# A change to a kernel

A Trainium2 kernel in Tile. Each change is traced through the code before it is run; then its result is given, and at the end why.

## The kernel

This version passes the check below. Parts that the changes do not touch are left out, as marked.

~~~python
from contextlib import ExitStack
import numpy as np
import concourse.bass as bass
import concourse.tile as tile
from concourse import mybir
from concourse.masks import make_identity
F32 = mybir.dt.float32
F32R = mybir.dt.float32r
BF16 = mybir.dt.bfloat16
I16 = mybir.dt.int16
I32 = mybir.dt.int32
AF = mybir.ActivationFunctionType
# ... lines 13 to 16 left out
B, N, D, H, DH = 8, 512, 320, 20, 16
M, C = 64, 192
FF = 1280
P = 128
NT = N // P
NG = H // 4
SC = DH ** -0.5
EPS = 1e-5
KT = ((0, 0), (1, 1), (0, 3), (1, 4), (3, 0), (4, 1), (2, 2), (5, 2))
# ... lines 26 to 49 stand in the diff
    def consts(self, ctx):
        tc, nc = self.tc, self.nc
        self.cp = cp = ctx.enter_context(tc.tile_pool(name="cp", bufs=1))
        self.dr = ctx.enter_context(tc.tile_pool(name="dr", bufs=1, space=DRAM))
        self.dr2 = ctx.enter_context(tc.tile_pool(name="dr2", bufs=2, space=DRAM))
        self.ident = cp.tile([P, P], F32, name="ident")
        make_identity(nc, self.ident)
        self.mask8 = cp.tile([P, 8], F32, name="mask8")
        self.dma(self.mask8, self.i["mask8"])
        self.one_row = cp.tile([8, P], F32, name="one_row")
        nc.vector.memset(self.one_row, 1.0)
        vecs = ["L0_xattn_n1_g", "L0_xattn_n1_b", "L0_xattn_n2_g", "L0_xattn_n2_b", "L0_xattn_n3_g", "L0_xattn_n3_b",
# ... lines 62 to 74 stand in the diff
        for t in range(3):
            pt = self.pst("dn")
            if t < 2:
                nc.tensor.transpose(pt[:, :nv], rows[:, t * P:(t + 1) * P], self.ident[:nv, :nv])
                nc.vector.tensor_copy(self.vt[:, t, :], pt[:, :nv])
            else:
                nc.tensor.transpose(pt[:, :nv], rows[:, 256:384], self.ident[:nv, :nv])
                nc.vector.tensor_copy(self.vt[:64, t, :], pt[:64, :nv])
                nc.vector.tensor_copy(self.vt[64:, t, :], pt[:64, :nv])
    def dma(self, dst, src):
        if dst.dtype == F32R:
            dst = dst.bitcast(F32)
        if src.dtype == F32R:
            src = src.bitcast(F32)
        self.nc.sync.dma_start(dst, src)
    def psum(self, ctx, **bufs):
        self.ps = ctx.enter_context(self.tc.tile_pool(name="ps", bufs=1, space=PSUM))
        self.pb = bufs
    def pst(self, tag):
        n, w = self.pb[tag]
        return self.ps.tile([P, 512 * w], F32, tag=tag, name=tag, bufs=n)
# ... lines 96 to 105 left out
    def split(self, dst, raw, gname, pieces):
        nc = self.nc
        for s, n, d in pieces:
            for t in range(3):
                hi, lo, src = dst[:, t, d:d + n], dst[:, 3 + t, d:d + n], raw[:, t, s:s + n]
                if gname is None:
                    nc.scalar.copy(hi, src)
                    nc.vector.tensor_tensor(lo, src, hi.bitcast(F32), ALU.subtract)
                else:
                    g = self.vec(gname, t)
                    nc.scalar.activation(hi, src, AF.Copy, scale=g)
                    nc.vector.scalar_tensor_tensor(lo, src, g, hi.bitcast(F32), ALU.mult, ALU.subtract)
# ... lines 118 to 126 left out
        pt = self.pst("dn")
# ... lines 128 to 133 left out
    def dense_t(self, ps, w, c0, m, x):
        for k, (wi, xi) in enumerate(KT):
            self.nc.tensor.matmul(ps[:m, :], w[:, wi, c0:c0 + m], x[:, xi, :], start=k == 0, stop=k == 7)
            if k % 2:
                yield 432
    def dense_n(self, ps, w, c0, x, t):
        for k, (wi, xi) in enumerate(KT):
            self.nc.tensor.matmul(ps[:, :D], x[:, xi, t * P:(t + 1) * P], w[:, wi, c0:c0 + D], start=k == 0, stop=k == 7)
            if k % 4 == 3:
                yield 544
    def layer_norm(self, xts, x):
        nc, wk = self.nc, self.wk
        st = wk.tile([P, NT, 6], F32, tag="ln_st", name="ln_st")
        mv = wk.tile([P, NT, 2], F32, tag="ln_mv", name="ln_mv")
        for t in range(NT):
            nc.vector.bn_stats(st[:, t, :], xts[t])
            nc.vector.bn_aggr(mv[:, t, :], st[:, t, :])
        ve = wk.tile([P, NT], F32, tag="ln_ve", name="ln_ve")
        y = wk.tile([P, NT], F32, tag="ln_y", name="ln_y")
        u = wk.tile([P, NT], F32, tag="ln_u", name="ln_u")
        nc.vector.tensor_scalar(ve, mv[:, :, 1], EPS, None, ALU.add)
        nc.vector.tensor_scalar(u.bitcast(I32), ve.bitcast(I32), 1, None, ALU.logical_shift_right)
        nc.vector.tensor_scalar(y.bitcast(I32), u.bitcast(I32), -1.0, float(0x5f3759df), ALU.mult, ALU.add)
        for _ in range(3):
            nc.vector.scalar_tensor_tensor(u, y, -0.5, y, ALU.mult, ALU.mult)
            nc.vector.tensor_tensor(u, u, ve, ALU.mult)
            nc.vector.scalar_tensor_tensor(y, u, 1.5, y, ALU.add, ALU.mult)
        mn = wk.tile([P, NT], F32, tag="ln_mn", name="ln_mn")
        nc.vector.tensor_scalar(mn, mv[:, :, 0], -1.0, None, ALU.mult)
        ns = []
        for t in range(NT):
            n = wk.tile([P, D + 64], F32, tag="ln_n", name="ln_n", bufs=4)
# ... lines 166 to 172 stand in the diff
                ts = slice(t * P, (t + 1) * P)
                if k < 2:
                    nc.tensor.transpose(pt[:, ts], ns[t][:, k * P:(k + 1) * P], self.ident)
                else:
                    nc.tensor.transpose(pt[:, ts], ns[t][:, 256:384], self.ident)
            nc.scalar.copy(x[:, k, :], pt)
            if k < 2:
                nc.vector.tensor_tensor(x[:, 3 + k, :], pt, x[:, k, :].bitcast(F32), ALU.subtract)
            else:
                nc.vector.tensor_tensor(x[64:, 2, :], pt[64:], x[64:, 2, :].bitcast(F32), ALU.subtract)
            yield 900
# ... lines 184 to 188 left out
    def load_x(self, src, b):
        x = self.wk.tile([P, NT, D], F32, tag="xin", name="xin", bufs=self.xbufs)
        self.dma(x, src[b].rearrange("(t p) d -> p t d", p=P))
        return [x[:, t, :] for t in range(NT)]
# ... lines 193 to 216 left out
    def layer0_attention(self, ctx0):
        tc, nc, nb = self.tc, self.nc, self.nb
        i = self.i
        with ExitStack() as ctx:
            self.cur = w = ctx.enter_context(tc.tile_pool(name="a0w", bufs=1))
            self.psum(ctx, dn=(2, 1), sm=(2, 1), st=(2, 1), av=(2, 1))
# ... lines 223 to 236 left out
            with ExitStack() as c2:
                self.wk = c2.enter_context(tc.tile_pool(name="a0p", bufs=2))
                pc = self.pst("dn")
                for k, nm in enumerate(("q1", "k1")):
# ... lines 241 to 282 left out
            with ExitStack() as c2:
                fp = c2.enter_context(tc.tile_pool(name="fill", bufs=1))
                zr = fp.tile([20, DH, N], F32, name="zr")
                nc.gpsimd.memset(zr, 0.0)
                for z in qd + q2d:
                    self.dma(z.rearrange("j p r s n -> (j p) r s n")[:, :, 3, :], zr)
# ... lines 289 to 306 stand in the diff
                nc.gpsimd.memset(v[64:128, :, 48:49], 1.0)
            for v in vaug:
                nc.gpsimd.memset(v, 1.0)
            self.wk = wk = ctx.enter_context(tc.tile_pool(name="a0k", bufs=2))
            self.xbufs = 1
            hd, weighed = {}, set()
            def head(b):
                xts = self.load_x(i["x"], b)
                X = wk.tile([P, 5, N], F32R, tag="Xh", name="Xh", bufs=1)
                yield from self.layer_norm(xts, X)
                for mt in range(5):
                    pt = self.pst("dn")
                    yield from self.dense_t(pt, wqk, mt * P, P, X)
                    hl = wk.tile([P, 2, N], F32R, tag="hl", name="hl")
                    nc.scalar.activation(hl[:, 0, :], pt, AF.Identity, bias=cqk[:, mt:mt + 1])
                    nc.vector.scalar_tensor_tensor(hl[:, 1, :], pt, cqk[:, mt:mt + 1], hl[:, 0, :].bitcast(F32), ALU.add, ALU.subtract)
                    if mt < 4:
                        self.put_stack((qd, kd)[mt % 2][b % 2], mt % 2, hl, 8 * (mt // 2), 0, 8)
                    else:
                        self.put_stack(qd[b % 2], 0, hl, 16, 0, 4)
                        self.put_stack(kd[b % 2], 1, hl, 16, 64, 4)
                while b >= 2 and b - 2 not in weighed:
                    yield 300
                va = vaug[b % 2]
                for t in range(NT):
                    pt = self.pst("dn")
                    yield from self.dense_n(pt, wv, 0, X, t)
                    nc.vector.tensor_tensor(va[:, t, 0:340].rearrange("p (h s) -> p h s", s=17)[:, :, 0:16],
                                            pt[:, :D].rearrange("p (h s) -> p h s", s=16),
                                            cv.rearrange("p (h s) -> p h s", s=16), ALU.add)
                hd[b] = va
            def stacks(b, g):
                k = (b * NG + g) % SB
                qs, ks = qst[k], kst[k]
                self.dma(qs, qd[b % 2][2 * g:2 * g + 2].rearrange("j p r s n -> (p r s) j n"))
                self.dma(ks, kd[b % 2][2 * g:2 * g + 2].rearrange("j p r s n -> (p r s) j n"))
                return qs, ks
            def maxes(b, g, qs, ks):
                mg = wk.tile([P, 16], F32, tag="mg", name="mg")
                for j in range(2):
                    for t in range(NT):
                        for p in range(2):
                            o = 64 * p
                            sm = self.pst("sm")
                            nc.tensor.matmul(sm, qs[o:o + 64, j, t * P:(t + 1) * P], ks[o:o + 64, j, :], start=True, stop=True)
                            cc = 8 * p + 4 * j + t
                            nc.vector.tensor_reduce(mg[:, cc:cc + 1], sm, AX.X, ALU.max, negate=True)
                            yield
                pt = self.pst("dn")
                nc.tensor.transpose(pt[:16, :P], mg, self.ident)
                mT = wk.tile([16, P], F32R, tag="mT", name="mT")
                nc.scalar.copy(mT, pt[:16, :P])
                for p in range(2):
                    self.dma(qs[64 * p + 3:64 * p + 4, :, :], mT[8 * p:8 * p + 8, :])
# ... lines 361 to 389 stand in the diff
            def tail(b, ud):
                XA = wk.tile([P, 5, N], F32R, tag="Xt", name="XA")
                yield from self.normalise(ud, XA)
                x1 = []
                xall = wk.tile([P, NT, D], F32, tag="xr", name="xr", bufs=1)
                self.dma(xall, i["x"][b].rearrange("(t p) d -> p t d", p=P))
                for t in range(NT):
                    xr = xall[:, t, :]
                    nc.gpsimd.tensor_tensor(xr, xr, bo, ALU.add)
                    pt = self.pst("dn")
                    yield from self.dense_n(pt, wo, 0, XA, t)
                    nc.vector.tensor_tensor(xr, pt[:, :D], xr, ALU.add)
                    x1.append(xr)
                if self.stop == "attn0":
                    for t in range(NT):
                        self.dma(self.out[b, t * P:(t + 1) * P, :], x1[t])
                    return
                X = wk.tile([P, 5, N], F32R, tag="Xt", name="X")
                yield from self.layer_norm(x1, X)
                for t in range(NT):
                    nc.gpsimd.tensor_tensor(x1[t], x1[t], bo2, ALU.add)
                kb = slice(b * M, (b + 1) * M)
                k2v = k2d.rearrange("(j p r) l n -> p l r j n", p=2, r=16)
                for p in range(2):
                    o = 64 * p
                    for s, l in ((0, 0), (1, 0), (2, 1)):
                        self.dma(k2st[o + s:o + 64:4, :, o:o + 64], k2v[p, l, :, :, kb])
# ... lines 417 to 420 left out
                m2 = wk.tile([P, NG, 2, 2, NT], F32, tag="m2", name="m2")
                for k in range(3):
# ... lines 423 to 425 left out
                    yield from self.dense_t(pt, wq2, k * P, m, X)
                    hl = wk.tile([P, 2, N], F32R, tag="hl", name="hl")
                    nc.scalar.activation(hl[:m, 0, :], pt[:m], AF.Identity, bias=cq2[:m, k:k + 1])
                    nc.vector.scalar_tensor_tensor(hl[:m, 1, :], pt[:m], cq2[:m, k:k + 1], hl[:m, 0, :].bitcast(F32), ALU.add, ALU.subtract)
                    self.put_stack(q2d[b % 2], 0, hl, 8 * k, 0, nh)
                    kbd = wk.tile([P, 8, M], F32R, tag="kbd", name="kbd")
                    nc.gpsimd.tensor_tensor(kbd[:m, :nh, :], k2h[:m, k, kb].bitcast(F32).unsqueeze(1).to_broadcast([m, nh, M]),
                                            self.mask8[:m, :nh].unsqueeze(2).to_broadcast([m, nh, M]), ALU.mult)
                    for t in range(NT):
                        sm = self.pst("sm")
                        nc.tensor.matmul(sm[:, :nh * M], hl[:m, 0, t * P:(t + 1) * P], kbd[:m, :nh, :], start=True, stop=True)
                        nc.vector.tensor_reduce(m2[:, 2 * k:2 * k + nh // 4, :, :, t], sm[:, :nh * M].rearrange("q (g j p m) -> q g p j m", p=2, j=2, m=M),
                                                AX.X, ALU.max, negate=True)
                        yield 216
# ... lines 440 to 442 left out
                nc.scalar.copy(mT, pt[:80, :P])
                ud = self.dr2.tile([NG, P, N], F32, tag="ud2", name="ud2")
                for g in range(NG):
                    qs = q2st[g % 2]
                    self.dma(qs, q2d[b % 2][2 * g:2 * g + 2].rearrange("j p r s n -> (p r s) j n"))
# ... lines 448 to 459 stand in the diff
                    av = self.pst("av")
                    for j in range(2):
                        nc.tensor.matmul(av[64 * j:64 * j + 64, :], vb[:, 2 * g + j, :], pps[j], start=True, stop=True)
                    yield 850
                    us = wk.tile([P, N], F32, tag="us", name="us")
                    nc.scalar.copy(us, av)
                    self.dma(ud[g], us)
                XA = wk.tile([P, 5, N], F32R, tag="Xt", name="XA")
                yield from self.normalise(ud, XA)
# ... lines 469 to 502 stand in the diff
                    bg.add("t", tail(b, uds.pop(b)))
            bg.finish("t")
    def normalise(self, ud, XA):
        nc, wk = self.nc, self.wk
        sums = wk.tile([4 * H, P], F32, tag="sums", name="sums")
# ... lines 508 to 513 stand in the diff
        for k in range(3):
            n = 8 if k < 2 else 4
            at = wk.tile([P, N], F32, tag="at", name="at")
            rb = wk.tile([P, N], F32, tag="rb", name="rb")
            for o in (0,) if k < 2 else (0, 64):
                self.dma(at[o:o + 16 * n, :], uv[8 * k:8 * k + n, 0:16, :])
# ... lines 520 to 526 stand in the diff
        if k < 2:
            nc.gpsimd.tensor_tensor(XA[:, 3 + k, :], at, XA[:, k, :].bitcast(F32), ALU.subtract)
        else:
            nc.gpsimd.tensor_tensor(XA[64:, 2, :], at[64:, :], XA[64:, 2, :].bitcast(F32), ALU.subtract)
    def feed_forward(self, pre, names, gelu, src, dst):
        tc, nc, i = self.tc, self.nc, self.i
        gn, bn, w1, b1, w2, b2 = (pre + n for n in names)
        with ExitStack() as ctx:
            self.cur = w = ctx.enter_context(tc.tile_pool(name="ffw", bufs=1))
            self.psum(ctx, dn=(2, 1), sm=(2, 1), st=(2, 1), av=(2, 1))
# ... lines 537 to 541 left out
            with ExitStack() as c2:
                self.wk = c2.enter_context(tc.tile_pool(name="ffp", bufs=2))
# ... lines 544 to 548 left out
                for q in range(5):
# ... lines 550 to 554 left out
                    nc.vector.tensor_tensor(c1[:, 4 * q:4 * q + 4], c1[:, 4 * q:4 * q + 4], pc[:, :4], ALU.add)
# ... lines 556 to 560 left out
            self.wk = wk = ctx.enter_context(tc.tile_pool(name="ffk", bufs=2))
            self.xbufs = 2
            for b in range(self.nb):
                xts = self.load_x(src, b)
                X = wk.tile([P, 5, N], F32R, tag="X", name="X")
                drain(self.layer_norm(xts, X))
                for t in range(NT):
                    nc.gpsimd.tensor_tensor(xts[t], xts[t], bo, ALU.add)
                hh = []
                for j in range(10):
                    pg = self.pst("sm")
                    drain(self.dense_t(pg, W1, FF + j * P, P, X))
                    ge = wk.tile([P, N], F32, tag="ge", name="ge")
                    nc.scalar.activation(ge, pg, gelu, bias=c1[:, 10 + j:11 + j])
                    pa = self.pst("st")
                    drain(self.dense_t(pa, W1, j * P, P, X))
                    pr = wk.tile([P, N], F32, tag="pr", name="pr")
                    nc.vector.scalar_tensor_tensor(pr, pa, c1[:, j:j + 1], ge, ALU.add, ALU.mult)
                    hl = wk.tile([P, 2, N], F32R, tag="fhl", name="fhl", bufs=12)
                    nc.gpsimd.tensor_scalar(hl[:, 0, :], pr, 1.0, 0.0, ALU.mult, ALU.add)
                    nc.gpsimd.tensor_tensor(hl[:, 1, :], pr, hl[:, 0, :].bitcast(F32), ALU.subtract)
                    hh.append(hl)
                for t in range(NT):
                    ts = slice(t * P, (t + 1) * P)
                    pt = self.pst("av")
# ... lines 586 to 591 left out
                    nc.vector.tensor_tensor(z, pt[:, :D], xts[t], ALU.add)
                    self.dma(dst[b, ts, :], z)
    def all_max(self, t, n):
        nc, sc = self.nc, self.sc
        pt = self.pst("dn")
        nc.tensor.transpose(pt[:n, :P], t, self.ident)
        m = sc.tile([n, 1], F32, tag="am_m", name="am_m")
        nc.vector.tensor_reduce(m, pt[:n, :P], AX.X, ALU.max)
        d = sc.tile([n, n], F32, tag="am_d", name="am_d")
        nc.vector.tensor_scalar(d, self.ident[:n, :n], m, None, ALU.mult)
        pt = self.pst("dn")
        nc.tensor.matmul(pt[:, :n], self.one_row[:n, :], d, start=True, stop=True)
        return pt[:, :n]
    def layer1_qkv(self, src):
        tc, nc, i = self.tc, self.nc, self.i
        with ExitStack() as ctx:
            self.cur = w = ctx.enter_context(tc.tile_pool(name="q1w", bufs=1))
# ... lines 609 to 649 left out
            for b in range(self.nb):
                xts = self.load_x(src, b)
                X = wk.tile([P, 5, N], F32R, tag="X", name="X")
                drain(self.layer_norm(xts, X))
                for mt in range(5):
                    pt = self.pst("sm")
                    drain(self.dense_t(pt, wqk, mt * P, P, X))
# ... lines 657 to 660 left out
                for t in range(NT):
                    pt = self.pst("sm")
                    drain(self.dense_n(pt, wv, 0, X, t))
                    nc.vector.tensor_tensor(self.vf[:, b, t, :], pt[:, :D], cv, ALU.add)
                nc.vector.tensor_reduce(mx[:, b, 5:6], self.vf[:, b, :, :], AX.XY, ALU.max, apply_absolute_value=True)
            nb = self.nb
# ... lines 667 to 674 left out
            self.step, self.inv = self.sc.tile([P, 5], F32, name="step"), self.sc.tile([P, 6], F32, name="inv")
# ... lines 676 to 692 left out
    def layer1_sums(self):
        tc, nc, nb = self.tc, self.nc, self.nb
# ... lines 695 to 742 left out
    def place_ctx(self):
# ... lines 744 to 748 left out
        for ii in range(4):
            for g in range(NG):
                self.dma(self.k2bd[32 * ii:32 * ii + 16, ii // 2, g, :, ii % 2, :], kv[ii, g])
# ... lines 752 to 756 left out
    def weight_step(self, sums2d, cfac, name):
        nc, sc = self.nc, self.sc
        mn = sc.tile([P, 1], F32, tag="ws_mn", name="ws_mn")
        nc.vector.memset(mn, -3.0e38)
        nc.vector.tensor_reduce(mn[:sums2d.shape[0]], sums2d, AX.X, ALU.min)
        nc.vector.tensor_scalar(mn[:sums2d.shape[0]], mn[:sums2d.shape[0]], -1.0, None, ALU.mult)
        g = self.all_max(mn, 1)
        dw = sc.tile([P, 1], F32, name=name + "_dw")
        nc.vector.tensor_scalar(dw, g, -1.0, None, ALU.mult)
        nc.vector.reciprocal(dw, dw)
        nc.vector.tensor_scalar(dw, dw, 1e-8, 1.0 / 255.0, ALU.max, ALU.mult)
        ic = sc.tile([P, 1], F32, name=name + "_ic")
        nc.vector.reciprocal(ic, cfac)
        nc.vector.tensor_scalar(ic, ic, -1.0, None, ALU.mult)
        return dw, ic
    def layer1_attention(self, src, dst, dbg=None):
        tc, nc, nb, i = self.tc, self.nc, self.nb, self.i
        with ExitStack() as ctx:
            self.cur = w = ctx.enter_context(tc.tile_pool(name="a1w", bufs=1))
            self.psum(ctx, dn=(2, 1), st=(2, 2), av=(2, 1))
# ... lines 777 to 783 left out
            with ExitStack() as c2:
                self.wk = c2.enter_context(tc.tile_pool(name="a1p", bufs=2))
# ... lines 786 to 795 left out
                n = nb * H * NT
                sums = self.sums.rearrange("p b h t -> p (b h t)")[:, :n]
                mneg = self.mneg.rearrange("p b h t -> p (b h t)")[:, :n]
                dw, ic = self.weight_step(sums, self.c1, "w1")
                kap = self.sc.tile([P, 1], F32, name="kap1")
                nc.vector.tensor_tensor(kap, dw, self.step[:, 2:3], ALU.mult)
                beta = self.wk.tile([P, n], F32, name="beta")
                nc.scalar.activation(beta, sums, AF.Ln, scale=dw)
                nc.vector.scalar_tensor_tensor(beta, beta, ic, mneg, ALU.mult, ALU.add)
# ... lines 805 to 820 left out
            self.wk = wk = ctx.enter_context(tc.tile_pool(name="a1k", bufs=2))
            def tail(b, ud):
                XA = wk.tile([P, 5, N], F32R, tag="Xt", name="XA")
                yield from self.gather(ud, XA)
                x1 = []
                xall = wk.tile([P, NT, D], F32, tag="xr", name="xr", bufs=2)
                self.dma(xall, src[b].rearrange("(t p) d -> p t d", p=P))
                for t in range(NT):
                    xr = xall[:, t, :]
                    nc.gpsimd.tensor_tensor(xr, xr, bo, ALU.add)
                    pt = self.pst("dn")
                    yield from self.dense_n(pt, wo, 0, XA, t)
                    nc.vector.tensor_tensor(xr, pt[:, :D], xr, ALU.add)
                    x1.append(xr)
                self.dma(dst[b].rearrange("(t p) d -> p t d", p=P), xall)
                X = wk.tile([P, 5, N], F32R, tag="Xt", name="X")
                yield from self.layer_norm(x1, X)
                for k in range(3):
                    m = P if k < 2 else 64
                    pt = self.pst("dn")
                    yield from self.dense_t(pt, wq2, k * P, m, X)
                    z = wk.tile([P, N], F32, tag="z", name="z")
# ... lines 843 to 849 stand in the diff
                if b + 1 < nb:
                    self.load_qk(b + 1, self.kst[(b + 1) % 2], self.qst[(b + 1) % 2])
                ud = self.dr2.tile([NG, P, N], F32, tag="ud", name="ud")
                for g in range(NG):
                    av = self.pst("av")
                    lag = []
                    def put(c2, ii, pb):
                        h = 4 * g + ii
                        for c in range(2):
                            cc = 2 * c2 + c
                            nc.tensor.matmul(av[32 * ii:32 * ii + 32, :], self.vI[:, b, cc, DH * h:DH * h + 32], pb[:, c, :],
                                             start=cc == 0, stop=cc == NT - 1)
                    for c2 in range(2):
                        for ii in range(4):
                            st = self.pst("st")
                            for c in range(2):
                                cc = 2 * c2 + c
                                nc.tensor.matmul(st[:, c * N:(c + 1) * N], kst[:, 4 * g + ii, cc * P:(cc + 1) * P], qst[:, g, :], start=True, stop=True)
                            pi = wk.tile([P, 2, N], I16, tag="pi", name="pi", bufs=3)
                            nc.scalar.activation(pi.rearrange("p c n -> p (c n)"), st, AF.Exp, scale=self.c1)
                            pb = wk.tile([P, 2, N], BF16, tag="pb", name="pb", bufs=6)
                            nc.vector.tensor_scalar(pb, pi, 255.0, 0.0, ALU.min, ALU.max)
                            lag.append((c2, ii, pb))
                            if len(lag) > 4:
                                put(*lag.pop(0))
                            bg.pull(700)
                    for z in lag:
                        put(*z)
                    us = wk.tile([P, N], F32, tag="us", name="us")
                    nc.scalar.activation(us, av, AF.Copy, scale=kap)
                    self.dma(ud[g], us)
                bg.finish("t")
                bg.add("t", tail(b, ud))
            bg.finish("t")
    def gather(self, ud, XA):
        wk = self.wk
        uv = ud.rearrange("g (i s) n -> (g i) s n", s=32)
        for k in range(3):
            n = 8 if k < 2 else 4
            at = wk.tile([P, N], F32, tag="at", name="at")
# ... lines 890 to 896 stand in the diff
        self.m2d = self.dr.tile([B, H, N], F32, name="m2d")
        self.s2d = self.dr.tile([B, 3, 4, 32, N], F32, name="s2d")
        with ExitStack() as ctx:
            self.psum(ctx, dn=(2, 1), sm=(2, 1), st=(2, 1), av=(2, 1))
            self.wk = wk = ctx.enter_context(tc.tile_pool(name="c1k", bufs=2))
# ... lines 902 to 905 left out
            nc.vector.tensor_scalar(self.step2, g, 1e-8, 1.0 / 127.0, ALU.max, ALU.mult)
            nc.vector.reciprocal(inv2, self.step2)
            self.c2 = self.sc.tile([P, 1], F32, name="c2")
            nc.vector.scalar_tensor_tensor(self.c2, self.step2, SC, self.step[:, 3:4], ALU.mult, ALU.mult)
# ... lines 910 to 919 left out
            for b in range(nb):
# ... lines 921 to 927 left out
                m2 = wk.tile([P, H, NT], F32, tag="m2", name="m2")
                for k in range(3):
# ... lines 930 to 933 left out
                    nc.gpsimd.tensor_tensor(kb[:m, :nh], self.k2q[:m, k, b * M:(b + 1) * M].unsqueeze(1).to_broadcast([m, nh, M]),
                                            self.mask8[:m, :nh].unsqueeze(2).to_broadcast([m, nh, M]), ALU.mult)
                    for t in range(NT):
                        sm = self.pst("sm")
                        nc.tensor.matmul(sm[:, :nh * M], q[:m, k, t * P:(t + 1) * P], kb[:m, :nh, :], start=True, stop=True)
                        nc.vector.tensor_reduce(m2[:, 8 * k:8 * k + nh, t], sm[:, :nh * M].rearrange("q (h m) -> q h m", m=M), AX.X, ALU.max, negate=True)
# ... lines 940 to 945 left out
                qs = wk.tile([P, NG, N], BF16, tag="q2s", name="q2s")
                self.dma(qs, self.q2I[b].rearrange("g i s n -> (i s) g n"))
                for k in range(3):
                    av = self.pst("av")
                    for jj in range(4 if k < 2 else 2):
                        j = 4 * k + jj
                        st = self.pst("st")
                        nc.tensor.matmul(st, self.k2bd[:, j % 2, j // 2, b].rearrange("p e m -> p (e m)"), qs[:, j // 2, :], start=True, stop=True)
                        pp = wk.tile([P, N], F32, tag="pp", name="pp", bufs=6)
                        nc.scalar.activation(pp, st, AF.Exp, scale=self.c2)
                        nc.tensor.matmul(av[32 * jj:32 * jj + 32, :], onep, pp, start=True, stop=True)
                    n = P if k < 2 else 64
                    us = wk.tile([P, N], F32, tag="us", name="us")
                    nc.vector.tensor_copy(us[:n], av[:n])
                    self.dma(self.s2d[b, k].rearrange("j s n -> (j s) n")[:n], us[:n])
    def put_parts(self, beta, dst, rows, n):
        nc, wk = self.nc, self.wk
        for k in range(3):
            pb = wk.tile([P, n], BF16, tag="ppb", name="ppb", bufs=3)
            nc.vector.tensor_copy(pb[:rows], beta)
            if k < 2:
                nc.vector.tensor_tensor(beta, beta, pb[:rows], ALU.subtract)
            self.dma(dst[:, 16 + k], pb[:rows])
    def layer1_cross(self, src, dst):
        tc, nc, nb, i = self.tc, self.nc, self.nb, self.i
        with ExitStack() as ctx:
            self.cur = w = ctx.enter_context(tc.tile_pool(name="x1w", bufs=1))
            self.psum(ctx, dn=(2, 1), st=(4, 1), av=(2, 1))
# ... lines 974 to 976 left out
            with ExitStack() as c2:
                self.wk = c2.enter_context(tc.tile_pool(name="x1p", bufs=2))
                raw = self.raw_load(self.wk, i["L1_xattn_Wo2"], 0, D)
                self.split(wo, raw, None, [(0, D, 0)])
                r = nb * H // 2
                sums = self.wk.tile([r, 2, N], F32, name="sum2")
                mneg = self.wk.tile([r, 2, N], F32, name="mneg2")
                beta = self.wk.tile([r, 2, N], F32, name="beta2")
                for b in range(nb):
                    self.dma(sums[10 * b:10 * b + 10], self.s2d[b].rearrange("k j s n -> (k j) s n")[0:10, 0:2, :])
                self.dma(mneg, self.m2d[:nb].rearrange("b (j p) n -> (b j) p n", p=2))
                dw, ic = self.weight_step(sums.rearrange("r p n -> r (p n)"), self.c2, "w2")
                kap = self.sc.tile([P, 1], F32, name="kap2")
                nc.vector.tensor_tensor(kap, dw, self.step[:, 4:5], ALU.mult)
                nc.scalar.activation(beta, sums, AF.Ln, scale=dw[:r])
                nc.vector.scalar_tensor_tensor(beta, beta, ic[:r], mneg, ALU.mult, ALU.add)
# ... lines 993 to 1000 left out
            self.wk = wk = ctx.enter_context(tc.tile_pool(name="x1k", bufs=2))
            def tail(b, ud):
                XA = wk.tile([P, 5, N], F32R, tag="Xt", name="XA")
                yield from self.gather(ud, XA)
                xall = wk.tile([P, NT, D], F32, tag="xr", name="xr", bufs=2)
                self.dma(xall, src[b].rearrange("(t p) d -> p t d", p=P))
                for t in range(NT):
                    xr = xall[:, t, :]
                    nc.gpsimd.tensor_tensor(xr, xr, bo, ALU.add)
                    pt = self.pst("dn")
# ... lines 1011 to 1017 stand in the diff
                ud = self.dr2.tile([NG, P, N], F32, tag="ud", name="ud")
                for g in range(NG):
                    av = self.pst("av")
                    for e in range(2):
                        st = self.pst("st")
                        nc.tensor.matmul(st, self.k2bd[:, e, g, b].rearrange("p e m -> p (e m)"), qs[:, g, :], start=True, stop=True)
                        pi = wk.tile([P, N], I16, tag="pi", name="pi", bufs=3)
                        nc.scalar.activation(pi, st, AF.Exp, scale=self.c2)
                        pb = wk.tile([P, N], BF16, tag="pb", name="pb", bufs=4)
                        nc.vector.tensor_scalar(pb, pi, 255.0, 0.0, ALU.min, ALU.max)
                        nc.tensor.matmul(av[64 * e:64 * e + 64, :], self.v2bd[:, b, 2 * g + e, :], pb, start=True, stop=True)
                        bg.pull(900)
                    us = wk.tile([P, N], F32, tag="us", name="us")
                    nc.scalar.activation(us, av, AF.Copy, scale=kap)
                    self.dma(ud[g], us)
                bg.finish("t")
                bg.add("t", tail(b, ud))
            bg.finish("t")
    def layer1(self, src, x1, x2, out):
        tc, nc = self.tc, self.nc
        self.qI = self.dr.tile([B, NG, 4, 32, N], BF16, name="qI")
        self.kI = self.dr.tile([B, H, DH, N], BF16, name="kI")
        with ExitStack() as ctx:
            self.sc = sc = ctx.enter_context(tc.tile_pool(name="sc", bufs=1))
# ... lines 1042 to 1047 left out
            with ExitStack() as c1:
                ap = c1.enter_context(tc.tile_pool(name="l1p", bufs=1))
                self.vI = ap.tile([P, B, NT, D + 16], BF16, name="vI")
                self.mneg = ap.tile([P, B, H, NT], F32, name="mneg")
                self.sums = ap.tile([P, B, H, NT], F32, name="sums")
                self.kst = [ap.tile([P, H, N], BF16, name=f"k1st{k}") for k in range(2)]
                self.qst = [ap.tile([P, NG, N], BF16, name=f"q1st{k}") for k in range(2)]
                nc.gpsimd.memset(self.vI[:, :, :, D:], 0.0)
                for k in self.kst:
                    nc.vector.tensor_copy(k.rearrange("p (g i) n -> p g i n", i=4), self.kpat.unsqueeze(1).unsqueeze(3).to_broadcast([P, NG, 4, N]))
                with tc.tile_pool(name="zq", bufs=1) as zp:
                    z = zp.tile([20, 16, N], BF16, name="zq")
                    nc.gpsimd.memset(z, 0.0)
                    for b in range(self.nb):
                        self.dma(self.qI[b].rearrange("g i s n -> (g i) s n")[:, 16:32, :], z)
                with ExitStack() as c2:
                    vp = c2.enter_context(tc.tile_pool(name="vfp", bufs=1))
# ... lines 1065 to 1069 left out
                self.layer1_attention(src, x1)
            if self.stop == "attn1":
                return
            k2p = ctx.enter_context(tc.tile_pool(name="k2p", bufs=1))
            self.k2bd = k2p.tile([P, 2, NG, B, 2, M], BF16, name="k2bd")
# ... lines 1075 to 1077 left out
            self.layer1_cross(x1, x2)
def build(tc, ins, out, nb=B, stop=None):
    net = Net(tc, ins, out, nb)
    net.stop = stop
    with ExitStack() as ctx:
        net.consts(ctx)
        net.xa = net.dr.tile([B, N, D], F32, name="xa")
        net.xb = net.dr.tile([B, N, D], F32, name="xb")
        net.layer0_attention(ctx)
        if stop in ("attn0", "cross0"):
            return
        net.feed_forward("L0_xattn_", ("n3_g", "n3_b", "ff_w1", "ff_b1", "ff_w2", "ff_b2"), AF.Gelu, net.xa, out if stop == "ff0" else net.xb)
        if stop == "ff0":
            return
        net.layer1(net.xb, out if stop == "attn1" else net.xa, out if stop == "cross1" else net.xb, out)
# ... lines 1093 to 1120 left out
~~~

## The check

Each version is built for the chip and then run in the instruction-level simulator with its race detector on. The run must end, and the outputs must be finite and agree with the reference within bounds. A version can fail by a data race, a semaphore race, a deadlock, NaN or inf, wrong values, a read of memory that it has not written, or a refusal by the build. The simulator fills memory that was never written with NaN and refuses most reads of bytes that still belong to an earlier tile. Tile gives a tile its slot at its first write; tiles of one tag take their slots in the order in which the code first writes them, while other ready work may be reordered; a deadlock over slots is found when the kernel is built.

## Change 1, to the kernel above

~~~diff
--- before.py
+++ after.py
@@ -26,24 +26,33 @@
 def drain(it):
     for _ in it:
         pass
+class Wait:
+    def __init__(self, ns):
+        self.ns = ns
 class Threads:
-    def __init__(self):
-        self.t, self.credit = {}, 0
+    def __init__(self, step):
+        self.t, self.credit, self.now, self.step = {}, 0, 0, step
     def add(self, key, it):
         self.finish(key)
-        self.t[key] = it
+        self.t[key] = [it, 0]
     def finish(self, key):
         if key in self.t:
-            drain(self.t.pop(key))
+            drain(self.t.pop(key)[0])
     def pull(self, ns):
-        self.credit = min(self.credit + ns, 2 * ns) if self.t else 0
-        while self.t and self.credit > 0:
-            key = next(iter(self.t))
-            it = self.t.pop(key)
-            c = next(it, None)
+        self.now += self.step
+        self.credit = min(self.credit + ns, 2 * ns)
+        while self.credit > 0:
+            ready = [k for k, v in self.t.items() if v[1] <= self.now]
+            if not ready:
+                return
+            v = self.t.pop(ready[0])
+            c = next(v[0], None)
             if c is not None:
-                self.t[key] = it
-                self.credit -= c
+                self.t[ready[0]] = v
+                if isinstance(c, Wait):
+                    v[1] = self.now + c.ns
+                else:
+                    self.credit -= c
 class Net:
     def __init__(self, tc, ins, out, nb=B):
         self.tc, self.nc, self.i, self.out, self.nb = tc, tc.nc, ins, out, nb
@@ -62,13 +71,13 @@
                 "L1_xattn_ln1_g", "L1_xattn_ln1_b", "L1_xattn_ln2_g", "L1_xattn_ln2_b", "L1_xattn_ln3_g", "L1_xattn_ln3_b"]
         nv = len(vecs)
         self.vix = {v: k for k, v in enumerate(vecs)}
-        rows = cp.tile([nv, D + 64], F32, name="vrows")
-        for k, v in enumerate(vecs):
-            self.dma(rows[k:k + 1, :D], self.i[v].rearrange("(o d) -> o d", o=1))
-        nc.vector.tensor_copy(rows[:, D:], rows[:, 256:D])
         self.vt = cp.tile([P, 3, nv], F32, name="vt")
         with ExitStack() as c2:
             self.psum(c2, dn=(2, 1))
+            rows = c2.enter_context(tc.tile_pool(name="vrows", bufs=1)).tile([nv, D + 64], F32, name="vrows")
+            for k, v in enumerate(vecs):
+                self.dma(rows[k:k + 1, :D], self.i[v].rearrange("(o d) -> o d", o=1))
+            nc.vector.tensor_copy(rows[:, D:], rows[:, 256:D])
             self.vec_columns(rows, nv)
     def vec_columns(self, rows, nv):
         nc = self.nc
@@ -166,7 +175,7 @@
             nc.gpsimd.tensor_scalar(n[:, :D], xts[t], mn[:, t:t + 1], y[:, t:t + 1], ALU.add, ALU.mult)
             nc.gpsimd.tensor_scalar(n[:, D:], xts[t][:, 256:], mn[:, t:t + 1], y[:, t:t + 1], ALU.add, ALU.mult)
             ns.append(n)
-        yield 0
+        yield Wait(5000)
         for k in range(3):
             pt = self.pst("dn")
             for t in range(NT):
@@ -289,18 +298,18 @@
                 nc.gpsimd.memset(zr[:, 0, :], 1.0)
                 for z in kd:
                     self.dma(z.rearrange("j p r s n -> (j p) r s n")[:, :, 3, :], zr)
-            SB = 3
+            SB = 4
             qst = [w.tile([P, 2, N], F32R, name=f"qst{k}") for k in range(SB)]
             kst = [w.tile([P, 2, N], F32R, name=f"kst{k}") for k in range(SB)]
             k2st = w.tile([P, 10, P], F32R, name="k2st")
             q2st = [w.tile([P, 2, N], F32R, name=f"q2st{k}") for k in range(2)]
             v2bd = [w.tile([P, 10, 64], F32, name=f"v2bd{k}") for k in range(2)]
             vaug = [w.tile([P, NT, H * 17 + 16], F32, name=f"vaug{k}") for k in range(2)]
-            one = w.tile([P, N], F32, name="one")
+            one = w.tile([10, 64], F32, name="one")
             nc.vector.memset(one, 1.0)
             nc.gpsimd.memset(k2st.bitcast(F32), 0.0)
             for p in range(2):
-                self.dma(k2st[64 * p + 3:64 * p + 4, :, 64 * p:64 * p + 64].bitcast(F32), one[0:10, 0:64])
+                self.dma(k2st[64 * p + 3:64 * p + 4, :, 64 * p:64 * p + 64].bitcast(F32), one)
             for v in v2bd:
                 nc.gpsimd.memset(v, 0.0)
                 nc.gpsimd.memset(v[0:64, :, 16:17], 1.0)
@@ -361,29 +370,25 @@
             def weigh(b, g, qs, ks, ud):
                 va = hd[b]
                 av = self.pst("av")
-                lag = []
-                def put(c, ii, pp):
-                    h = 4 * g + ii
-                    nc.tensor.matmul(av[32 * ii:32 * ii + 32, :], va[:, c, 17 * h:17 * h + 32], pp, start=c == 0, stop=c == NT - 1)
-                for c in range(NT):
+                last = []
+                for c in range(NT + 1):
+                    here = []
                     for ii in range(4):
-                        p, j = ii % 2, ii // 2
-                        o = 64 * p
-                        st = self.pst("st")
-                        nc.tensor.matmul(st, ks[o:o + 64, j, c * P:(c + 1) * P], qs[o:o + 64, j, :], start=True, stop=True)
-                        pp = wk.tile([P, N], F32, tag="pp", name="pp", bufs=8)
-                        nc.scalar.activation(pp, st, AF.Exp, scale=SC)
-                        lag.append((c, ii, pp))
-                    yield
-                    yield
-                    if c:
-                        for z in lag[:4]:
-                            put(*z)
-                        lag = lag[4:]
-                    yield
-                    yield
-                for z in lag:
-                    put(*z)
+                        if c < NT:
+                            p, j = ii % 2, ii // 2
+                            o = 64 * p
+                            st = self.pst("st")
+                            nc.tensor.matmul(st, ks[o:o + 64, j, c * P:(c + 1) * P], qs[o:o + 64, j, :], start=True, stop=True)
+                            pp = wk.tile([P, N], F32, tag="pp", name="pp", bufs=7)
+                            nc.scalar.activation(pp, st, AF.Exp, scale=SC)
+                            here.append(pp)
+                        if c and ii == (1 if c < NT else 3):
+                            for q in range(4):
+                                h = 4 * g + q
+                                nc.tensor.matmul(av[32 * q:32 * q + 32, :], va[:, c - 1, 17 * h:17 * h + 32], last[q], start=c == 1, stop=c == NT)
+                        if c < NT:
+                            yield
+                    last = here
                 us = wk.tile([P, N], F32, tag="us", name="us")
                 nc.scalar.copy(us, av)
                 self.dma(ud[g], us)
@@ -448,12 +453,13 @@
                     for p in range(2):
                         r = 16 * g + 8 * p
                         self.dma(qs[64 * p + 3:64 * p + 4, :, :], mT[r:r + 8, :])
-                    yield 216
+                    if g < 2:
+                        yield Wait(2500)
                     pps = []
                     for j in range(2):
                         st = self.pst("st")
                         nc.tensor.matmul(st, k2st[:, 2 * g + j, :], qs[:, j, :], start=True, stop=True)
-                        pp = wk.tile([P, N], F32, tag="pp", name="pp", bufs=8)
+                        pp = wk.tile([P, N], F32, tag="pp", name="pp", bufs=7)
                         nc.scalar.activation(pp, st, AF.Exp, scale=SC)
                         pps.append(pp)
                         yield 300
@@ -469,34 +475,34 @@
                 for t in range(NT):
                     pt = self.pst("dn")
                     yield from self.dense_n(pt, wo2, 0, XA, t)
-                    z = wk.tile([P, D], F32, tag="x2", name="x2")
-                    nc.vector.tensor_tensor(z, pt[:, :D], x1[t], ALU.add)
-                    self.dma((self.out if self.stop == "cross0" else self.xa)[b, t * P:(t + 1) * P, :], z)
+                    nc.vector.tensor_tensor(x1[t], pt[:, :D], x1[t], ALU.add)
+                self.dma((self.out if self.stop == "cross0" else self.xa)[b].rearrange("(t p) d -> p t d", p=P), xall)
             groups = [(b, g) for b in range(nb) for g in range(NG)]
-            bg = Threads()
+            bg = Threads(1200)
             drain(head(0))
             if nb > 1:
                 bg.add("h", head(1))
             loaded = {0: stacks(0, 0), 1: stacks(0, 1)}
-            drain(maxes(0, 0, *loaded[0]))
+            def stream():
+                for k, (b, g) in enumerate(groups):
+                    if k and k + 1 < len(groups):
+                        loaded[k + 1] = stacks(*groups[k + 1])
+                        if g == NG - 2:
+                            bg.finish("h")
+                            if b + 2 < nb:
+                                bg.add("h", head(b + 2))
+                    yield from maxes(b, g, *loaded[k])
+            ahead = stream()
+            for _ in range(24):
+                next(ahead)
             uds = {}
             for k, (b, g) in enumerate(groups):
                 if g == 0:
                     uds[b] = self.dr2.tile([NG, P, N], F32, tag="ud", name="ud")
-                if g == 3:
-                    bg.finish("h")
-                if k + 2 < len(groups):
-                    loaded[k + 2] = stacks(*groups[k + 2])
-                if g == 3 and b + 2 < nb:
-                    bg.add("h", head(b + 2))
-                am = maxes(*groups[k + 1], *loaded[k + 1]) if k + 1 < len(groups) else iter(())
-                n = 0
-                for _ in weigh(b, g, *loaded.pop(k), uds[b]):
-                    n += 1
-                    for _ in range(2 if n <= 6 else 1):
-                        next(am, None)
+                for _ in weigh(b, g, *loaded[k], uds[b]):
+                    next(ahead, None)
                     bg.pull(560)
-                drain(am)
+                del loaded[k]
                 if g == NG - 1:
                     weighed.add(b)
                     bg.finish("t")
@@ -508,6 +514,7 @@
         self.dma(sums, ud.rearrange("g (i s) (q n) -> g i s q n", s=32, q=4)[:, :, 16, :, :])
         rec = wk.tile([4 * H, P], F32, tag="rec", name="rec")
         nc.vector.reciprocal(rec, sums)
+        yield Wait(0)
         rd = self.dr2.tile([H, N], F32, tag="rd", name="rd")
         self.dma(rd.rearrange("h (q n) -> (h q) n", q=4), rec)
         uv = ud.rearrange("g (i s) n -> (g i) s n", s=32)
@@ -520,7 +527,7 @@
                 self.dma(rb[o:o + 16 * n, :], rd[8 * k:8 * k + n].unsqueeze(1).to_broadcast([n, 16, N]))
             nc.gpsimd.tensor_tensor(at, at, rb, ALU.mult)
             self.split_x(at, XA, k)
-            yield 0
+        yield Wait(18000)
     def split_x(self, at, XA, k):
         nc = self.nc
         nc.gpsimd.tensor_scalar(XA[:, k, :], at, 1.0, 0.0, ALU.mult, ALU.add)
@@ -843,7 +850,7 @@
                     nc.scalar.activation(z[:m], pt[:m], AF.Identity, bias=cq2[:m, k:k + 1])
                     nc.vector.tensor_reduce(self.mx2[:m, b, k:k + 1], z[:m], AX.X, ALU.max, apply_absolute_value=True)
                     self.dma(self.q2D[b, k, :m], z[:m])
-            bg = Threads()
+            bg = Threads(1000)
             self.load_qk(0, self.kst[0], self.qst[0])
             for b in range(nb):
                 kst, qst = self.kst[b % 2], self.qst[b % 2]
@@ -890,7 +897,7 @@
             for o in (0,) if k < 2 else (0, 64):
                 self.dma(at[o:o + 16 * n, :], uv[8 * k:8 * k + n, 0:16, :])
             self.split_x(at, XA, k)
-            yield 0
+        yield Wait(12000)
     def layer1_cross_sums(self):
         tc, nc, nb = self.tc, self.nc, self.nb
         self.q2I = self.dr.tile([B, NG, 4, 32, N], BF16, name="q2I")
@@ -1011,7 +1018,7 @@
                     yield from self.dense_n(pt, wo, 0, XA, t)
                     nc.vector.tensor_tensor(xr, pt[:, :D], xr, ALU.add)
                 self.dma(dst[b].rearrange("(t p) d -> p t d", p=P), xall)
-            bg = Threads()
+            bg = Threads(1000)
             for b in range(nb):
                 qs = wk.tile([P, NG, N], BF16, tag="q2s", name="q2s")
                 self.dma(qs, self.q2I[b].rearrange("g i s n -> (i s) g n"))
~~~

### Trace

1. Hunks in order.
- `Threads` gets a clock (`now`, `step`) and `Wait`. A waiting thread is skipped, and credit now accrues while none is ready.
- `vrows` moves from `cp` to a short pool inside `c2`.
- `layer_norm`: `yield 0` becomes `yield Wait(5000)`.
- `SB` 3 to 4 (`qst`, `kst`); `one` shrinks to [10, 64].
- `weigh`: new order of `pp` tiles and `av` matmuls, `pp` bufs 8 to 7.
- Cross part of `tail`: `Wait(2500)` for g < 2, `pp` bufs 7.
- `x2` tile dropped; the result goes in place into `xall`.
- Main loop: `stream()` runs loads, `head` switching and `maxes`, 24 steps ahead.
- `normalise`: `Wait(0)`, then `Wait(18000)`. `gather`: `Wait(12000)`. Two `Threads(1000)`.

2. `vrows`. The DMAs write columns 0:320 and the copy writes 320:384. `vec_columns` reads up to 384 inside the same `with`. It closes.

3. `one`. The source was `one[0:10, 0:64]` and is now the whole [10, 64] tile, memset before the DMA. The same 640 elements move. It closes for the printed use.

4. Space in layer 0. Added: two tiles of 2*512*4, so 8192 B. Removed: 1792 (`one`), 1536 (`vrows`), 2048 (`pp`), 2560 (two `x2` of 1280), so 7936 B. The net is +256 B. The total cannot be formed from the printed lines.

5. `weigh`. For c = 0, four `pp` are made and nothing is put. For c = 1, after ii = 1, `va[:, 0]` meets `last[0..3]` with start true. For c = 4, ii = 3 puts `va[:, 3]` with stop true. The four outputs lie in different quadrants, and the Trainium skill's PSUM page makes the zero region bank by quadrant, so the start flags do not clear each other. Yields are 16. Live `pp` reach 4 + 2, plus 2 held by a suspended tail, which is 8 against 7 slots. The eighth is the second tile of `here`. The puts that free `last` do not need it, so they can go ahead. It closes.

6. `stream` against slots. `maxes` yields 16 times. Stream index k starts at next number 16k+1, which is step 9 of main group k-2. It then loads k+1 into slot (k+1)%4, the slot of group k-3, whose `weigh` is already traced. The `mT` DMA of group k runs at next 16k+17, and 16k+24 have run when its `weigh` starts. At the end, next 16K+1 falls inside main group K-2. It closes.

7. Could `bg.finish("h")` spin in `while b >= 2 and b - 2 not in weighed`? Head(2) is drained at stream index 8, in main group 6. `weighed.add(0)` came after group 4. Generally the drain comes in main group 5b+6 and the add after 5b+4. `stacks(0, 4)` is issued before head(2) is added, so the DRAM stacks are read before being overwritten. Both close.

8. In-place result. `x1[t]` are slices of `xall`. All four are written before the single DMA, and (t p) matches p t. It closes.

9. `layer_norm` is shared by `head` and `tail` through one pool `a0k`. `ln_n` has bufs=4, and one call writes four `n` tiles, freed only after the k = 2 transposes. May two calls overlap? Head(b+2) is now added just before pull 25 of batch b (group 1, step 9). Before, it was pull 49 (g == 3), well after the tail's first layer norm.

10. Batch 0, by hand. Head(1) leaves credit -140 after pull 24. Head(2) waits at pull 25 and resumes at 30. Its twentieth 432 comes at pull 48. From pull 49 it spins on 300s with a 15-pull cycle, and credit is -220 after pull 80.

11. Batch 1, threads in the order head(2), tail(0).
- Pull 1: credit 340, head 544, -204.
- Pull 2: 356, tail returns `Wait(0)`, head 544, -188.
- Pull 3: 372, tail returns `Wait(18000)`, ready at pull 18; head, -172.
- Head(2) ends at pull 9; credit fills to 1120.
- Pull 18: tail `dense_n` takes three 544s, -512. Pulls 19 to 23 take one each, eight in all, -432.
- Pull 24: credit 128, tail enters `layer_norm`, writes its four `n`, `Wait(5000)`, ready at pull 29.
- Before pull 25: head(3) is added. Pull 25: head(3) writes its four `n` in code order and waits, ready at pull 30.
- Pull 29: credit 1120, tail k = 0 and k = 1, -680. The order is now head, tail.
- Pull 30: -120, nothing runs. Pull 31: 440, head is first: head k = 0, -460.
- Pull 32: 100, tail k = 2.

12. The code order of `dn` first writes is therefore tail pt0, tail pt1, head pt0, tail pt2, apart from other users.
- Head pt0 is written by a transpose of head `ns[0]`.
- Head `ns[0]` needs an `ln_n` slot. All four belong to tail(0) and are released after its k = 2 transposes.
- Those transposes first write tail pt2, which must follow head pt0 in tag `dn`.
The cycle closes on itself. Reordering other ready work does not break it, because both ends are held by tag order and slots.

13. Does a condition excuse it? Head(3) is added in batch 1 only if `b + 2 < nb`, so nb must be at least 4. `build` defaults to nb=B=8. The call in the check is in lines left out.

14. Remaining places. `normalise` and `gather` put their `Wait` after the loop, and `drain` ignores the value. In layer 1 only tails run as background threads, so no two layer norms overlap there.

15. Weighing. The data paths, `stream` and the space count show no certain fault. The overlap of the two layer norms is fixed by the Python order, hence the same on every build with eight batches. The forecast is a slot deadlock found at the build; the doubts are the batch count and how strictly tag order binds.

Verdict before the run: it deadlocks (chance of passing: 24 in 100).

### Result

The version deadlocked.

~~~text
DeadlockException: Deadlock detected!
Tile kbd_2610 (needed by I-2611, InstTensorTensor from kernel.py::437) is waiting for a slot of tag 'kbd' (without tag= or offset=, a tile's tag is its name) of pool 'a0k' (bufs=2); all of that tag's slots are held by kbd_2318, kbd_2456.
Tile xr_3169 (needed by I-3170, InstDMACopy from kernel.py::98) is waiting for a slot of tag 'xr' (without tag= or offset=, a tile's tag is its name) of pool 'a0k' (bufs=1); all of that tag's slots are held by xr_1893.
Tile xin_3317 (needed by I-3318, InstDMACopy from kernel.py::98) is waiting for a slot of tag 'xin' (without tag= or offset=, a tile's tag is its name) of pool 'a0k' (bufs=1); all of that tag's slots are held by xin_2041.
Tile ln_n_2071 (needed by I-2072, InstTensorScalarPtr from kernel.py::175) is waiting for a slot of tag 'ln_n' (without tag= or offset=, a tile's tag is its name) of pool 'a0k' (bufs=4); all of that tag's slots are held by ln_n_2013, ln_n_2016, ln_n_2019, ln_n_2022.
If the tiles on a line above must be live at the same time, raise bufs= for their tag or give some of them another tag.
  line 1124, in kernel: with tile.TileContext(nc) as tc:
~~~

## Trying a fix

Steps 9 to 12 found it: `ln_n_2071` is head(3)'s, the holders `ln_n_2013` to `ln_n_2022` are tail(0)'s. The `kbd`, `xr` and `xin` lines follow. Repair: no yield between one norm's transposes, since the earlier waiter resumes first; this needs no further `ln_n` slots.

~~~diff
--- before.py
+++ after.py
@@ -190,5 +190,5 @@
             else:
                 nc.vector.tensor_tensor(x[64:, 2, :], pt[64:], x[64:, 2, :].bitcast(F32), ALU.subtract)
-            yield 900
+        yield 2700
     def put_stack(self, dst, kind, hl, h0, p0, n):
         d = dst.rearrange("j p r s n -> (j p r) s n")[16 * h0:16 * (h0 + n)]
~~~

At pull 29 tail(0) now emits all three `dn` tiles before head(3) emits one, so its four `ln_n` slots are released independently of head(3). Threads resume in the order in which they began waiting, and both `finish` calls come well after the norms. No space is added. The 2700 debt shifts later interleavings, and a hidden fault over `pp` with 7 slots, shared tags or the uncounted space total may remain. Chance of passing: 77 in 100.

The patched version passed the check.

The run confirms that with the three groups of norm transposes unbroken no slot deadlock remains; it was not run on a chip. The patch cures the fault. It gives up the turns of the other thread and of the main loop between those groups, wherever `layer_norm` runs in a background thread. It still rests on the earlier waiter resuming first. "Threads resume in the order in which they began waiting" is true of two equal waits, such as the two `Wait(5000)` of the norms, and not of all waits: a thread in `Wait(18000)` can resume after one that began a `Wait(5000)` later. "both `finish` calls come well after the norms" holds for the batch counted in step 11; other batches were not counted.

## Why change 1 failed

The rule that decides is the check's own: tiles of one tag are first written in code order. It binds the shared `dn` tag, while `ln_n` has slots for one norm at a time. The message shows the `ln_n` link; the `dn` link follows from the code. In the passing kernel `head` was added at `g == 3`, just before pull 49, when the tail's layer norm was past.

On a chip. The build stops while the instructions are being ordered, so no program exists and nothing reaches a chip.

The trace in hindsight. The forecast was right, by the real cause. Steps 11 and 12 decided it.

Step 14 is false in "`normalise` and `gather` put their `Wait` after the loop": `normalise` also has `yield Wait(0)` before its loop, as step 11 itself used.

Step 13 left the batch count open, since the call stands in left-out lines. `head(3)` needs at least four batches; if `xin_2041` is its load, the later `xin_3317` is likely that of `head(4)`, which needs at least five. How strictly tag order binds, the doubt of step 15, is settled in the forecast's favour. The patched version keeps `pp` at seven slots and passed, which agrees with step 5.

To carry over. When a change moves the start of one generator or adds a wait inside a routine that two generators share, run their interleaving by hand and check whether one can be parked holding all slots of a tag while its release needs a tile that comes later in another shared tag.
